# A change to a kernel

A Trainium2 kernel in raw Bass. Each change is traced through the code before it is run; then its result is given, and at the end why.

## The kernel

This version passes the check below. Parts that the changes do not touch are left out, as marked.

~~~python
from collections import namedtuple
from contextlib import ExitStack
import numpy as np
import concourse.bass as bass
from concourse import mybir
F32 = mybir.dt.float32
ALU = mybir.AluOpType
ACT = mybir.ActivationFunctionType
AX = mybir.AxisListType
P = 128
D = 128
B, S = 32, 64
NT = 8
HT = 4
GROUP = NT * P
NG = B * S // GROUP
HEADS, HD = 16, 8
E = 8
# ... lines 19 to 22 left out
INNER, WH = 1024, 64
# ... lines 24 to 67 left out
def lay_out(i):
# ... lines 69 to 72 left out
    def attention(name, wq, wk, wv, wo):
        small[name + "_wq"], small[name + "_wk"] = wq, wk
        small[name + "_wv"], small[name + "_wo"] = pair_columns(wv), wo
# ... lines 76 to 132 left out
    turned = w[:, :2 * INNER].reshape(D, 2 * HEADS, 2, 32)[:, :, ::-1].reshape(D, 2 * INNER)
# ... lines 134 to 148 left out
def signals(core, names):
    words = names.split()
    turns = core.turns
    first = turns.taken
    turns.taken += len(words)
    return namedtuple("Signals", words)(*core.halves[turns.half][first:turns.taken])
class Turns:
    half, taken = 1, 0
class Core:
    def __init__(self, nc, ctx, where, big):
        self.nc, self.ctx, self.where = nc, ctx, where
        self.halves = [[ctx.enter_context(nc.semaphore(f"signal_{h}_{i}")) for i in range(SIGNALS)]
# ... lines 161 to 163 left out
        self.big = {"L1_qkv": self.buf("L1_qkv", big["L1_qkv"])}
        layers = [[n for n in big if n[:3] == layer] for layer in ("L0f", "L1f", "L2f")]
        place = self.buf("experts_weights", [P, max(sum(big[n][1] for n in layer) for layer in layers)])
        for layer in layers:
            at = 0
            for n in layer:
# ... lines 170 to 175 stand in the diff
        self.hn = self.buf("hn", [P, NT, D])
        self.hT = self.buf("hT", [P, GROUP])
        self.ctx_tok = self.buf("ctx_tok", [P, NT, D])
        self.ctxT = self.buf("ctxT", [P, GROUP])
        self.q_apart = self.buf("q_apart", [P, NT, 2, 2, S])
# ... lines 181 to 190 stand in the diff
        self.decay3 = self.buf("decay3", [P, S])
        self.vx = self.buf("vx", [P, NT, 2, HEADS // 2, 2 * (HD + 1)])
        self.minus_half = self.buf("minus_half", [P, 2 * HEADS])
        self.q_of_h = self.buf("q_of_h", [P, 3 * D])
        self.v_of_h = self.buf("v_of_h", [P, D])
        self.counts = self.buf("counts", [P, E])
        self.tiny = self.buf("tiny", [P, NT, 16, E])
# ... lines 198 to 203 left out
        self.turns.half, self.turns.taken = 1 - self.turns.half, 0
# ... lines 205 to 207 left out
    def buf(self, name, shape):
        return self.ctx.enter_context(self.nc.sbuf_tensor(name, shape, F32))
    def w(self, name):
        at, n, rows = self.where[name]
        return self.small[0:rows, at:at + n]
    def room(self, k, n=1):
        return self.arena[:, k * 1024:(k + n) * 1024]
class SomeTiles(Core):
    def __init__(self, c, first, end):
        own, columns = slice(first, end), slice(first * P, end * P)
        self.nt, self.own_tiles = end - first, own
# ... lines 219 to 221 left out
        self.bias0, self.decay3, self.minus_half, self.counts = c.bias0, c.decay3, c.minus_half, c.counts
        self.scaled_bias, self.row_open, self.count_open = c.scaled_bias, c.row_open, c.count_open
# ... lines 224 to 231 stand in the diff
    ap = ap.unsqueeze(dim)
    shape = list(ap.shape)
    shape[dim] = n
    return ap.to_broadcast(shape)
def tok(t):
    return slice(t * P, (t + 1) * P)
# ... lines 238 to 241 left out
NORM = "stats moments square var_eps rstd scaled weighted ready "
def norm_vector(c, v, s, src, dst, kind="mean", weight=None, shift=None):
# ... lines 244 to 250 left out
    for t in range(c.nt):
# ... lines 252 to 257 left out
        if weight is not None:
            v.wait_ge(s.scaled, t + 1)
            v.tensor_tensor(dst[:, t], dst[:, t], weight, ALU.mult)\
                .then_inc(s.ready if shift is None else s.weighted, 1)
        if shift is not None:
            v.wait_ge(s.weighted, t + 1)
            v.tensor_tensor(dst[:, t], dst[:, t], shift, ALU.add).then_inc(s.ready, 1)
def norm_gpsimd(c, g, s, eps, kind="mean"):
    mean, var = c.moments[:, :, 0], c.moments[:, :, 1]
    g.wait_ge(s.moments, c.nt)
    if kind == "rms":
        g.tensor_tensor(c.rstd[:], mean, mean, ALU.mult).then_inc(s.square, 1)
        g.wait_ge(s.square, 1)
        g.tensor_tensor(c.rstd[:], c.rstd[:], var, ALU.add).then_inc(s.square, 1)
        g.wait_ge(s.square, 2)
        var = c.rstd[:]
# ... lines 274 to 283 stand in the diff
def turn_scalar(c, act, s, dst, half=0):
    for t in range(4 * half, 4 * half + 4):
        act.wait_ge(s.turned_ps, t + 1)
        act.copy(dst[:, tok(t)], c.ps[:, t % 4, 0:P]).then_inc(s.turned, 1)
def attention(c, n, keys_from="h", mode="plain", q_scale=1.0, exp_scale=1.0, bias=False,
# ... lines 289 to 299 stand in the diff
    if mode == "sparse":
        sp = signals(c, "row_starts top less_max summed candidates tau compared row_open open_ps count_open step "
                     "shifted_tau less_tau")
    kvT = c.hT if keys_from == "h" else c.ctxT
# ... lines 304 to 310 stand in the diff
    of_tiles = lambda half, k: c.tiny[:, 4 * half:4 * half + 4, 4 * k:4 * k + 4].rearrange("p t a b -> p t (a b)")
    sums, rms_of = (lambda t: of_tiles(t // 4, 0)[:, t % 4]), (lambda t: of_tiles(t // 4, 1)[:, t % 4])
    squares = lambda t: c.room(5)[:, (t % 4) * 256:(t % 4 + 1) * 256]
    scores_ps = lambda t: c.ps[:, 2 * (t % 2):2 * (t % 2) + 2].rearrange("p m n -> p (m n)")
    q_ps = lambda t: c.ps[:, 4 + t % 4, 0:P]
    k_ps = lambda t: c.ps[:, 4 + t % 4, P:2 * P]
    maps_ps = lambda t: c.ps[:, 4 + t % 4, 0:3 * D]
    maps = lambda t: c.room(3 + t % 4 // 2)[:, (t % 2) * 512:(t % 2) * 512 + 3 * D]
    o_ps = lambda t: c.ps[:, 6 + t % 2, 0:144]
    oT_ps = lambda t: c.ps[:, 6 + t % 2, 256:256 + P]
    y_ps = lambda t: c.ps[:, 6 + t % 2, 384:384 + P]
# ... lines 322 to 324 left out
    with nc.Block() as block:
        if loads:
            @block.sync
            def _(sp):
                for m in ("L1f_w1", "L1f_w2"):
                    sp.wait_ge(c.loaded[m], 16)
                for m in loads:
                    sp.dma_start(c.big[m][:], c.dram[m]).then_inc(c.loaded[m], 16)
        @block.tensor
# ... lines 334 to 340 stand in the diff
                    if t >= 4:
                        pe.wait_ge(s.qk_read, t - 3)
                    if mode == "latent":
# ... lines 344 to 429 left out
        def _(act):
# ... lines 431 to 443 left out
            def take_queries_and_keys(t):
                act.wait_ge(s.k_ps, t + 1)
                halves_of = lambda a: a.rearrange("p (m k) -> p m k", m=2)
                if bias:
                    if t == 0:
                        act.wait_ge(s.bias_scaled, 1)
                    for m in range(2):
                        for b in range(2):
                            last = act.activation(c.q_apart[part(b), t, m, b], q_ps(t)[part(b), part(m)],
                                                  ACT.Identity, bias=c.scaled_bias[part(b), m:m + 1],
                                                  scale=q_scale)
                    last.then_inc(s.q_ready, 1)
                    for m in range(2):
                        last = act.activation(kc[:, t, m], k_ps(t)[:, part(m)], ACT.Identity,
                                              bias=c.w(n + "_bk")[:, m:m + 1])
                    last.then_inc(s.qk_read, 1)
                    return
                for b in range(2):
                    own = c.q_apart[part(b), t, :, b]
                    if mode == "latent":
                        last = act.activation(own, halves_of(q_ps(t)[part(b)]), ACT.Identity,
                                              scale=c.w("L2a_qn")[part(b)])
# ... lines 466 to 487 left out
            def weights(k):
# ... lines 489 to 492 left out
                act.activation(buf(k), buf(k), ACT.Relu if mode == "sparse" else ACT.Exp,
                               scale=exp_scale).then_inc(s.probs_ready, 1)
            for k in range(nt + 3):
# ... lines 496 to 513 left out
                if k < nt and mode != "sparse":
                    weights(k)
        @block.gpsimd
        def _(g):
            c.begin(g)
# ... lines 519 to 525 stand in the diff
                row_starts = c.room(6)[:, 0:nt * HEADS * TOP]
                g.memset(row_starts, 1.0).then_inc(sp.row_starts, 1)
# ... lines 528 to 545 stand in the diff
                for t in tiles:
                    v.wait_ge(l.squared, t + 1)
                    v.tensor_reduce(sums(t), heads(squares(t)), AX.X, ALU.add).then_inc(l.sums, 1)
                mean, inv, work = (of_tiles(half, k) for k in range(3))
                v.wait_ge(l.sums, 4 * half + 4)
                v.tensor_scalar(mean, mean, 1.0 / HD, 1.1920929e-07, ALU.mult, ALU.add).then_inc(l.means, 1)
# ... lines 552 to 554 left out
                v.tensor_tensor(work, mean, inv, ALU.mult).then_inc(l.step, 1)
# ... lines 556 to 573 left out
            def shift(t):
# ... lines 575 to 588 left out
                src = ps
                if mode != "plain":
                    src = shaped
# ... lines 592 to 602 left out
            def add(t):
                x = c.h if rms else c.x
                v.wait_ge(s.y_ps, t + 1)
                v.tensor_tensor(x[:, t], x[:, t], y_ps(t), ALU.add).then_inc(s.y_added, 1)
                if out_bias:
                    v.wait_ge(s.y_added, t + 1)
                    v.tensor_tensor(x[:, t], x[:, t], c.w(n + "_bo"), ALU.add).then_inc(s.biased, 1)
            def less_threshold(t):
                shaped = buf(t).rearrange("p (h k) -> p h k", k=S)
                v.tensor_tensor(shaped, shaped, bcast(c.row_inv[:, t], 2, S), ALU.subtract)\
# ... lines 613 to 619 stand in the diff
                    else:
                        shift(k)
                if 0 <= k - 2 < nt:
# ... lines 623 to 635 stand in the diff
            last = v.max(out=top[:, HEADS * t + h], in_=z(t)[:, h * S:(h + 1) * S])
        last.then_inc(sp.top, 1)
    v.wait_ge(sp.top, c.nt)
    v.tensor_copy(of_head, top[:, :, 0]).then_inc(s.max_ready, 1)
    v.wait_ge(s.max_ready, 1)
    v.tensor_tensor(top, top, bcast(of_head, 2, TOP), ALU.subtract).then_inc(sp.less_max, 1)
# ... lines 642 to 668 left out
def sort_rows(c, v, step, t, z):
# ... lines 670 to 672 left out
    src, at = spare[1], 0
# ... lines 674 to 676 left out
    while k <= S:
        j = k // 2
        while j >= 1:
            dst = spare[at % 2]
# ... lines 681 to 690 left out
            src = dst
            j //= 2
        k *= 2
    sums = spare[at % 2]
    v.tensor_tensor_scan(sums, c.room(1), src, 0.0, ALU.mult, ALU.add).then_inc(step, 1)
    v.wait_ge(step, done + at + 1)
    v.scalar_tensor_tensor(out=shaped(src), in0=shaped(sums), scalar=-1.0,
# ... lines 698 to 700 left out
    v.tensor_reduce(c.row_inv[:, t], shaped(src), AX.X, ALU.max).then_inc(step, 1)
    v.wait_ge(step, done + at + 3)
# ... lines 703 to 711 stand in the diff
    vT = [c.room(2)[:, i * 512:(i + 1) * 512] for i in range(2)]
    score = c.room(3)[:, 0:512].rearrange("p (b m e) -> p b m e", b=2, e=32)
    score_ps = c.ps[:, 0:2, 0:256].rearrange("p b (m e) -> p b m e", e=32)
    row = c.tiny[:, 0].rearrange("p a b -> p (a b)")
# ... lines 716 to 719 left out
    with nc.Block() as block:
        @block.tensor
        def _(pe):
            pe.wait_ge(s.q_ready, 2)
# ... lines 724 to 748 left out
            last.then_inc(s.y_ps, 1)
        @block.scalar
        def _(act):
            for i, n in enumerate(SETS):
                act.activation(vT[i], c.ctxT[:], ACT.Identity, bias=c.w("L0x_bv" + n),
                               scale=c.w("L0x_wv" + n)).then_inc(s.v_ready, 1)
            act.wait_ge(s.shifted, 1)
            act.activation(score, score, ACT.Exp, scale=D ** -0.5).then_inc(s.exp_ready, 1)
            for m in range(4):
                act.wait_ge(s.turned_ps, m + 1)
                act.copy(blocks_of[:, m * 512:(m + 1) * 512], c.ps[:, 2 + m]).then_inc(s.turned, 1)
# ... lines 760 to 775 stand in the diff
                v.wait_ge(s.q_scaled, i + 1)
                v.tensor_tensor(q[i], q[i], bcast(c.w("L0x_bq" + n), 1, HT), ALU.add).then_inc(s.q_ready, 1)
            v.wait_ge(s.scores_ps, 1)
            v.tensor_reduce(stat(0), score_ps, AX.X, ALU.max).then_inc(s.max_ready, 1)
            v.wait_ge(s.max_ready, 1)
            v.tensor_tensor(score, score_ps, bcast(stat(0), 3, 32), ALU.subtract).then_inc(s.shifted, 1)
            v.wait_ge(s.exp_ready, 1)
# ... lines 783 to 793 left out
            v.wait_ge(s.y_ps, 1)
            y = c.att[:]
            v.scalar_tensor_tensor(out=y, in0=c.ps[:, 6].rearrange("p (t d) -> p t d", t=HT), scalar=2.0,
                                   in1=bcast(c.w("L0x_wp"), 1, HT), op0=ALU.mult, op1=ALU.mult)\
                .then_inc(s.doubled, 1)
            v.wait_ge(s.doubled, 1)
# ... lines 800 to 805 stand in the diff
    v.wait_ge(s.logits_ps, NT)
    v.tensor_copy(T[:, :, 0], c.ps[:, bank, 0:NT * E].rearrange("p (t e) -> p t e", t=NT))\
# ... lines 808 to 816 left out
def experts(c, n, top, gated):
# ... lines 818 to 827 stand in the diff
    tiles_of = lambda i: range(HT * (i // E), HT * (i // E) + HT)
    hidden = lambda i: c.room(2 * (i % 2), 2)[0:width].rearrange("p (c n) -> p c n", c=chunks)
    act_buf = lambda k: c.room(4)[0:width, (k % 2) * 512:(k % 2 + 1) * 512]
    T = c.tiny
    wT = c.room(5)[0:E]
    ps_small = 7
    with nc.Block() as block:
# ... lines 835 to 841 stand in the diff
                          c.w(n + ("_wr" if n == "L0f" else "_gate")), start=True, stop=True)\
                    .then_inc(s.logits_ps, 1)
            def up(i):
                tokens = c.hT[:, 512 * (i // E):512 * (i // E) + 512]
                for j in range(chunks):
# ... lines 847 to 849 left out
                    if gated:
                        for w, bank, sig in (("w1", 0, s.up_ps), ("w3", 2, s.gate_ps)):
                            if k >= 2:
                                pe.wait_ge(s.hidden_ready, k - 1)
# ... lines 854 to 900 left out
        def _(act):
            for half in range(2):
                turn_scalar(c, act, s, c.hT, half)
            def activate(i):
                for j in range(chunks):
# ... lines 906 to 911 left out
                    else:
# ... lines 913 to 919 left out
                        else:
                            act.activation(out, c.ps[:, k % 4], ACT.Gelu).then_inc(s.hidden_ready, 1)
# ... lines 922 to 925 left out
            if n == "L0f":
                for half in range(2):
                    act.wait_ge(s.wT_ps, 4 * half + 4)
                    act.copy(wT[:, half * 512:(half + 1) * 512], c.ps[0:E, 6 - half]).then_inc(s.wT_ready, 1)
            for i in range(1, PASSES):
                activate(i)
# ... lines 932 to 945 stand in the diff
                    norm_vector(c, v, r, c.h, c.hn, "mean", c.w(n + "_gamma"), c.w(n + "_beta"))
                v.tensor_tensor(c.x[:], c.x[:], c.h[:], ALU.add).then_inc(s.base, 1)
            route_vector(c, v, s, top, ps_small)
# ... lines 949 to 1006 left out
            if n == "L0f":
                v.wait_ge(s.rank_ps, NT)
                for t in range(NT):
                    v.tensor_tensor(c.x[:, t], c.x[:, t], c.ps[:, 7 - t // 4, tok(t % 4)], ALU.add)\
                        .then_inc(s.base, 1)
            if gated:
                hide(0)
            for i in range(PASSES):
                if gated and i + 1 < PASSES:
                    hide(i + 1)
                v.wait_ge(s.down_ps, i + 1)
                for q, t in enumerate(tiles_of(i)):
                    if i % E == 0:
                        v.wait_ge(s.base, t + 1 if n == "L0f" else 1)
                    else:
                        v.wait_ge(s.added, HT * (i - 1) + q + 1)
# ... lines 1023 to 1036 stand in the diff
    sines = lambda k: c.room((2, 8)[k])
    values = lambda t: c.room((3, 7)[t % 2])
# ... lines 1039 to 1041 left out
    with nc.Block() as block:
        @block.sync
        def _(sp):
            for m in ("L0f_w1", "L0f_w2"):
                sp.wait_ge(c.loaded[m], 16)
            for m in ("L1f_w1", "L1f_w2"):
                sp.dma_start(c.big[m][:], c.dram[m]).then_inc(c.loaded[m], 16)
# ... lines 1049 to 1055 stand in the diff
                if t > 0 or k > 0:
                    pe.wait_ge(s.by_sin, 2 * t + k)
                if t > 0:
                    pe.wait_ge(s.scored, t)
# ... lines 1060 to 1064 left out
                last.then_inc(s.plain_ps, 1)
# ... lines 1066 to 1131 left out
        def _(act):
            for half in range(NT // 4):
                turn_scalar(c, act, s, c.hT, half)
            for k in range(NT + 1):
# ... lines 1136 to 1146 left out
                for j in range(2):
                    act.wait_ge(s.probsT_ps, 2 * t + j + 1)
                    if t > 0:
                        act.wait_ge(s.o_ps, t)
                    act.copy(probsT[:, j * 512:(j + 1) * 512], c.ps[:, 4 + j]).then_inc(s.probsT_ready, 1)
                act.wait_ge(s.o_ps, t + 1)
                if t > 0:
                    act.wait_ge(s.mid_ps, t)
                for u in range(2):
                    act.copy(outT[:, u * 512:(u + 1) * 512], c.ps[:, 6 + u]).then_inc(s.o_ready, 1)
                act.wait_ge(s.mid_ps, t + 1)
                act.activation(c.oT[:, tok(t)], c.ps[:, 6, 0:P], ACT.Relu).then_inc(s.mid_ready, 1)
                act.wait_ge(s.y_ps, t + 1)
                act.copy(c.att[:, t], c.ps[:, 7, 0:P]).then_inc(s.y_ready, 1)
# ... lines 1161 to 1174 stand in the diff
                if t > 0:
                    v.wait_ge(s.scores_ps, t)
                    if k == 0:
                        v.wait_ge(s.q_rotated, t)
                v.tensor_tensor(cos(room), cos(banks(0)), bcast(c.w("rope_cos"), 1, 2 * CH), ALU.mult)\
                    .then_inc(s.by_cos, 1)
                v.tensor_tensor(cos(sines(k)), cos(banks(2)), bcast(c.w("rope_sin"), 1, 2 * CH), ALU.mult)\
                    .then_inc(s.by_sin, 1)
                if k == 1:
                    v.wait_ge(s.by_cos, 2 * t + 2)
                    v.wait_ge(s.by_sin, 2 * t + 2)
                    v.tensor_tensor(roomk, roomk, sines(1), ALU.add).then_inc(s.k_rotated, 1)
            def soften(t):
                v.wait_ge(s.scores_ps, t + 1)
                if t > 0:
                    v.wait_ge(s.probsT_ps, 2 * t)
                v.tensor_tensor(cos(probs), cos(banks(0)), bcast(c.w("causal"), 1, HEADS), ALU.add)\
                    .then_inc(s.scored, 1)
                v.wait_ge(s.scored, t + 1)
                v.tensor_reduce(c.row_max[:, t], cos(probs), AX.X, ALU.max).then_inc(s.max_ready, 1)
                v.wait_ge(s.max_ready, t + 1)
                v.tensor_tensor(cos(probs), cos(probs), bcast(c.row_max[:, t], 2, S), ALU.subtract)\
                    .then_inc(s.shifted, 1)
                v.wait_ge(s.exp_ready, t + 1)
                v.tensor_reduce(c.row_max[:, t], cos(probs), AX.X, ALU.add).then_inc(s.sum_ready, 1)
                v.wait_ge(s.sum_ready, t + 1)
                v.reciprocal(c.row_inv[:, t], c.row_max[:, t]).then_inc(s.inv_ready, 1)
# ... lines 1202 to 1221 stand in the diff
    H4, W = 4, 32
    T = lambda i: c.tiny[:, :, i, 0:H4]
    gates = c.tiny[:, :, 0]
# ... lines 1225 to 1228 left out
    stats = c.room(6)[:, 0:NT * H4 * 6].rearrange("p (t h k) -> p t h k", t=NT, k=6)
    moments = c.room(6)[:, 512:512 + NT * H4 * 2].rearrange("p (t h k) -> p t h k", t=NT, k=2)
    eps = c.room(6)[:, 768:768 + NT * H4].rearrange("p (t h) -> p t h", t=NT)
    rstd = c.room(6)[:, 896:896 + NT * H4].rearrange("p (t h) -> p t h", t=NT)
    hs = c.att[:].rearrange("p t (h d) -> p t h d", d=W)
    values = c.room(7, 2).rearrange("p (t b d) -> p t b d", t=NT, b=2)
    with nc.Block() as block:
        @block.sync
        def _(sp):
            for b in range(2):
                for u in range(2):
                    sp.dma_start(values[part(u), :, b], c.context[c.group, part(b), c.own_tiles]).then_inc(s.values, 16)
# ... lines 1241 to 1247 stand in the diff
                    last = pe.matmul(c.ps[:, 7, t * 8:t * 8 + 8], src[:, tok(t)], c.w(f"L2x_g{m}"),
                                     start=(m == 0), stop=(m == 2))
                last.then_inc(s.gates_ps, 1)
            pe.wait_ge(s.turned, NT)
# ... lines 1252 to 1258 left out
            pe.wait_ge(s.log_f, 1)
# ... lines 1260 to 1289 left out
        def _(act):
            for half in range(2):
                turn_scalar(c, act, s, c.hT, half)
            act.wait_ge(s.magnitude, 1)
            act.activation(T(1), T(1), ACT.Exp).then_inc(s.exp_ready, 1)
            act.wait_ge(s.exp_ready, 1)
            act.activation(T(1), T(1), ACT.Ln, bias=1.0).then_inc(s.log_ready, 1)
            act.wait_ge(s.shifted, 1)
            act.activation(weights, weights, ACT.Exp).then_inc(s.weights_ready, 1)
            act.wait_ge(s.top, 1)
            act.activation(T(7), T(6), ACT.Exp, scale=-1.0).then_inc(s.floor_exp, 1)
            for k in range(4):
                act.wait_ge(s.CT_ps, k + 1)
                act.copy(CT[:, k * 512:(k + 1) * 512], c.ps[:, 4 + k]).then_inc(s.CT_ready, 1)
# ... lines 1304 to 1318 stand in the diff
            v.wait_ge(s.gates_ready, 1)
            forget, enter = gates[:, :, 4:8], gates[:, :, 0:4]
            v.scalar_tensor_tensor(out=T(1), in0=forget, scalar=-1.0, in1=forget, op0=ALU.mult, op1=ALU.min)\
                .then_inc(s.magnitude, 1)
            v.tensor_scalar(T(2), forget, 0.0, None, ALU.min).then_inc(s.floor, 1)
            v.wait_ge(s.floor, 1)
            v.wait_ge(s.log_ready, 1)
            v.tensor_tensor(T(3), T(2), T(1), ALU.subtract).then_inc(s.log_f, 1)
# ... lines 1327 to 1329 left out
            v.tensor_tensor(T(4), enter, T(13), ALU.subtract).then_inc(s.input, 1)
# ... lines 1331 to 1377 left out
            for t in range(NT):
                for h in range(H4):
                    v.wait_ge(s.head_stats, t * H4 + h + 1)
                    v.bn_aggr(moments[:, t, h], stats[:, t, h]).then_inc(s.head_moments, 1)
# ... lines 1382 to 1387 left out
            for t in range(NT):
                last = v.tensor_tensor(hs[:, t], hs[:, t], bcast(rstd[:, t], 2, W), ALU.mult)
            last.then_inc(s.scaled_heads, 1)
            v.wait_ge(s.scaled_heads, 1)
# ... lines 1392 to 1397 stand in the diff
    s = signals(c, NORM + TURN + "logits_ps logits_ready top_ready less_max exps total inv prob "
                "two eps_added eps_inv factor up_ps hidden_ready down_ps y_ready added")
    T = c.tiny
    hidden = c.room(0, 2).rearrange("p (c n) -> p c n", c=HC)
    with nc.Block() as block:
        @block.tensor
        def _(pe):
            turn_tensor(c, pe, s.ready, s, c.hn)
            for t in range(HT):
                pe.wait_ge(s.turned, t + 1)
                pe.matmul(c.ps[:, 7, t * E:(t + 1) * E], c.hT[:, tok(t)], c.w("L3f_gate"), start=True,
                          stop=True).then_inc(s.logits_ps, 1)
            for j in range(HC):
                pe.matmul(c.ps[:, j], c.w("L3f_up")[:, j * P:(j + 1) * P], c.hT[:], start=True,
                          stop=True).then_inc(s.up_ps, 1)
            pe.wait_ge(s.hidden_ready, HC)
            for t in range(HT):
                for j in range(HC):
                    last = pe.matmul(c.ps[:, 4, tok(t)], hidden[:, j, tok(t)],
                                     c.w("L3f_down")[:, j * D:(j + 1) * D], start=(j == 0), stop=(j == HC - 1))
                last.then_inc(s.down_ps, 1)
        @block.scalar
        def _(act):
            turn_scalar(c, act, s, c.hT)
            act.wait_ge(s.less_max, 1)
            act.activation(T[:, :, 2], T[:, :, 2], ACT.Exp).then_inc(s.exps, 1)
            for j in range(HC):
                act.wait_ge(s.up_ps, j + 1)
                act.activation(hidden[:, j], c.ps[:, j], ACT.Silu).then_inc(s.hidden_ready, 1)
        @block.gpsimd
        def _(g):
            c.begin(g)
            norm_gpsimd(c, g, s, 1e-6, "rms")
# ... lines 1431 to 1464 left out
    c.turns.half = 1
# ... lines 1466 to 1468 left out
        def _(sp):
            sp.dma_start(c.small[:], dram_small).then_inc(s.small, 16)
            sp.dma_start(c.big["L1_qkv"][:], dram_big["L1_qkv"]).then_inc(c.loaded["L1_qkv"], 16)
        @block.gpsimd
        def _(g):
            g.memset(c.minus_half[:], -0.5).then_inc(s.constants, 1)
            g.memset(c.counts[:], 0.0).then_inc(s.constants, 1)
            g.memset(c.q_apart[:].rearrange("p t m b q -> p (t m b q)"), 0.0).then_inc(s.constants, 1)
            g.memset(c.vx[:].rearrange("p t b j n -> p (t b j n)"), 0.0).then_inc(s.constants, 1)
            g.wait_ge(s.constants, 4)
            for u in range(2):
                g.memset(c.vx[part(u)].rearrange("p t b j n -> p (t b j) n")[:, :, u * 9 + HD], 1.0)\
                    .then_inc(s.constants, 1)
        @block.tensor
        def _(pe):
            pe.wait_ge(s.small, 16)
            for k in range(S):
                for b in range(2):
                    last = pe.matmul(c.ps[part(b), k // 16, (k % 16) * 32:(k % 16) * 32 + 17],
                                     c.w("distance_onehot")[:, 63 - k:127 - k], c.w("distance_table"),
                                     start=True, stop=True)
            last.then_inc(s.tables_ps, 1)
            for i, (a, b) in enumerate((("dq", "uq"), ("dkv", "uk"), ("kr", "qr"), ("dkv", "uv"))):
                last = pe.matmul(c.ps[:, 4, i * P:(i + 1) * P], c.w("L2a_" + a), c.w("L2a_" + b),
                                 start=True, stop=True)
            last.then_inc(s.maps_ps, 1)
        @block.vector
        def _(v):
            v.wait_ge(s.tables_ps, 1)
            table = c.ps[:, 0:4].rearrange("p b (k n) -> p b k n", n=32)
            by_head = c.bias0[:].rearrange("p (h k) -> p h k", k=S)
            for q in range(4):
                v.tensor_copy(by_head[:, :, q * 16:(q + 1) * 16].rearrange("p h k -> p k h"),
                              table[:, q, :, 0:HEADS])
                v.tensor_copy(c.decay3[:, q * 16:(q + 1) * 16], table[:, q, :, HEADS])
            v.wait_ge(s.maps_ps, 1)
            for i in range(3):
                v.tensor_tensor(c.q_of_h[:, i * D:(i + 1) * D], c.ps[:, 4, i * P:(i + 1) * P],
                                c.w("head_block"), ALU.mult)
            v.tensor_tensor(c.v_of_h[:], c.ps[:, 4, 3 * P:4 * P], c.w("head_block_pairs"), ALU.mult)\
                .then_inc(s.maps, 1)
def load_group(c, x_dram, ctx_dram, big_dram, i):
# ... lines 1511 to 1516 stand in the diff
            sp.dma_start(c.x[:], x_dram[i]).then_inc(s.x, 16)
            sp.dma_start(c.ctx_tok[:], ctx_dram[i]).then_inc(s.ctx, 16)
            sp.dma_start(c.big["L0f_w1"][:], big_dram["L0f_w1"]).then_inc(c.loaded["L0f_w1"], 16)
            sp.dma_start(c.big["L0f_w2"][:], big_dram["L0f_w2"]).then_inc(c.loaded["L0f_w2"], 16)
            sp.wait_ge(s.x, 16)
            sp.wait_ge(s.ctx, 16)
        @block.tensor
        def _(pe):
            pe.wait_ge(s.ctx, 16)
            for t in range(NT):
                pe.transpose(c.ps[:, t // 4, tok(t % 4)], c.ctx_tok[:, t], c.w("ident")).then_inc(s.ctxT_ps, 1)
        @block.scalar
        def _(act):
            act.wait_ge(s.ctxT_ps, NT)
            for k in range(NT // 4):
                act.copy(c.ctxT[:, k * 512:(k + 1) * 512], c.ps[:, k]).then_inc(s.ctxT, 1)
# ... lines 1533 to 1538 stand in the diff
    s = signals(c, "out")
    with nc.Block() as block:
        @block.sync
        def _(sp):
            sp.dma_start(out_dram[i], c.x[:]).then_inc(s.out, 16)
            sp.wait_ge(s.out, 16)
        @block.gpsimd
        def _(g):
            c.begin(g)
# ... lines 1548 to 1551 left out
        def _(g):
            c.begin(g)
            for s in c.per_group:
                g.sem_clear(s)
def by_halves(c, sub_layer, *options):
    for k in range(NT // HT):
        sub_layer(SomeTiles(c, k * HT, (k + 1) * HT), *options)
STAGES = {
# ... lines 1560 to 1563 left out
    "L1x": lambda c: attention(c, "L1x", "ctx", exp_scale=HD ** -0.5),
    "L1f": lambda c: experts(c, "L1f", 1, False),
    "L2a": lambda c: attention(c, "L2a", mode="latent", exp_scale=HD ** -0.5, loads=("L2f_w1", "L2f_w3", "L2f_w2")),
# ... lines 1567 to 1573 stand in the diff
def decoder(nc, x, context, small, big, out, where, stages=tuple(STAGES), groups=NG):
    with ExitStack() as ctx:
        c = Core(nc, ctx, where, {n: a.shape for n, a in big.items()})
        c.dram = big
        c.loaded = {n: ctx.enter_context(nc.semaphore("loaded_" + n)) for n in big}
# ... lines 1579 to 1604 left out
~~~

## The check

Each version is built for the chip and then run in the instruction-level simulator with its race detector on. The run must end, and the outputs must be finite and agree with the reference within bounds. A version can fail by a data race, a semaphore race, a deadlock, NaN or inf, wrong values, a read of memory that it has not written, or a refusal by the build. The simulator fills memory that was never written with NaN and refuses most reads of bytes that still belong to an earlier tile.

## Change 1, to the kernel above

~~~diff
--- before.py
+++ after.py
@@ -170,6 +170,7 @@
                 rows, cols = big[n]
                 self.big[n] = place[0:rows, at:at + cols]
                 at += cols
+        self.experts_place = place
         self.nt, self.own_tiles = NT, slice(0, NT)
         self.x = self.buf("x", [P, NT, D])
         self.h = self.buf("h", [P, NT, D])
@@ -181,10 +182,10 @@
         self.scaled_bias = self.buf("scaled_bias", [P, 2])
         self.oT = self.buf("oT", [P, GROUP])
         self.att = self.buf("att", [P, NT, D])
-        self.stats = self.buf("stats_buf", [P, NT, 6])
-        self.moments = self.buf("moments_buf", [P, NT, 2])
-        self.var_eps = self.buf("var_eps_buf", [P, NT])
-        self.rstd = self.buf("rstd_buf", [P, NT])
+        self.norm_places = [(self.buf(f"stats_{k}", [P, NT, 6]), self.buf(f"moments_{k}", [P, NT, 2]),
+                             self.buf(f"var_eps_{k}", [P, NT]), self.buf(f"rstd_{k}", [P, NT]))
+                            for k in range(2)]
+        self.stats, self.moments, self.var_eps, self.rstd = self.norm_places[0]
         self.row_max = self.buf("row_max", [P, NT, HEADS])
         self.row_inv = self.buf("row_inv", [P, NT, HEADS])
         self.bias0 = self.buf("bias0", [P, HEADS * S])
@@ -224,8 +225,8 @@
         self.x, self.h, self.hn, self.att = c.x[:, own], c.h[:, own], c.hn[:, own], c.att[:, own]
         self.ctx_tok, self.vx, self.q_apart = c.ctx_tok[:, own], c.vx[:, own], c.q_apart[:, own]
         self.hT, self.ctxT, self.oT = c.hT[:, columns], c.ctxT[:, columns], c.oT[:, columns]
-        self.stats, self.moments = c.stats[:, own], c.moments[:, own]
-        self.var_eps, self.rstd = c.var_eps[:, own], c.rstd[:, own]
+        self.norm_places = [[a[:, own] for a in places] for places in c.norm_places]
+        self.stats, self.moments, self.var_eps, self.rstd = self.norm_places[0]
         self.row_max, self.row_inv = c.row_max[:, own], c.row_inv[:, own]
         self.tiny, self.index = c.tiny[:, own], c.index[:, own]
 def bcast(ap, dim, n):
@@ -274,10 +275,33 @@
     g.tensor_scalar(c.var_eps[:], var, eps, None, ALU.add).then_inc(s.var_eps, 1)
     g.wait_ge(s.var_eps, 1)
     g.tensor_tensor(c.rstd[:], c.var_eps[:], c.minus_half[:, 0:c.nt], ALU.pow).then_inc(s.rstd, 1)
+UNIT_NORM = "stats moments var_eps rstd normed"
+def unit_norm(c, k):
+    places = c.norm_places[k]
+    names = ["stats_of", "moments_of", "var_eps_of", "rstd_of"] + UNIT_NORM.split()
+    return namedtuple("UnitNorm", names)(*places, *signals(c, UNIT_NORM))
+def measure(v, m, src, u, n=1):
+    for t in range(u * n, u * n + n):
+        v.bn_stats(m.stats_of[:, t], src[:, t]).then_inc(m.stats, 1)
+    for t in range(u * n, u * n + n):
+        v.wait_ge(m.stats, t + 1)
+        v.bn_aggr(m.moments_of[:, t], m.stats_of[:, t]).then_inc(m.moments, 1)
+def invert(c, g, m, u, n=1):
+    own = slice(u * n, u * n + n)
+    g.wait_ge(m.moments, u * n + n)
+    g.tensor_scalar(m.var_eps_of[:, own], m.moments_of[:, own, 1], 1e-5, None, ALU.add).then_inc(m.var_eps, 1)
+    g.wait_ge(m.var_eps, u + 1)
+    g.tensor_tensor(m.rstd_of[:, own], m.var_eps_of[:, own], c.minus_half[:, 0:n], ALU.pow).then_inc(m.rstd, 1)
+def scale(v, m, src, dst, u, n=1):
+    v.wait_ge(m.rstd, u + 1)
+    for t in range(u * n, u * n + n):
+        v.tensor_scalar(dst[:, t], src[:, t], m.moments_of[:, t, 0:1], m.rstd_of[:, t:t + 1],
+                        ALU.subtract, ALU.mult).then_inc(m.normed, 1)
 TURN = "turned_ps turned "
 def turn_tensor(c, pe, ready, s, src, half=0, bank_free=None):
     for t in range(4 * half, 4 * half + 4):
-        pe.wait_ge(ready, t + 1)
+        if ready is not None:
+            pe.wait_ge(ready, t + 1)
         if half > 0:
             pe.wait_ge(bank_free, t - 3)
         pe.transpose(c.ps[:, t % 4, 0:P], src[:, t], c.w("ident")).then_inc(s.turned_ps, 1)
@@ -289,11 +313,13 @@
               out_bias=False, rms=False, loads=()):
     nc, nt = c.nc, c.nt
     c.turn_over()
-    s = signals(c, NORM + TURN + "k_ps v_ps q_ready kx_ready vx_ready scores_ps factored scored "
+    s = signals(c, TURN + "k_ps v_ps q_ready kx_ready vx_ready scores_ps factored scored "
                 "max_ready shifted probs_ready probsT_ps probsT_ready o_ps inv_ready att_ready oT_ps "
                 "oT_ready y_ps y_added biased values_read qk_read bias_scaled")
     if rms:
         r = signals(c, NORM)
+    else:
+        following = unit_norm(c, 1)
     if mode == "latent":
         l = signals(c, "maps_ps copied squared sums means root step q_normed k_normed k_weighted "
                     "keys_ready")
@@ -304,7 +330,9 @@
     kc = c.room(2)[:, 0:nt * P].rearrange("p (t m k) -> p t m k", t=nt, m=2)
     kx = lambda t: c.room(t % 2)
     if mode == "sparse":
-        buf = lambda t: c.room((3, 4, 5, 8)[t])
+        places = [c.room(k) for k in (3, 4, 5, 8)]
+        places += [c.experts_place[:, k * 1024:(k + 1) * 1024] for k in range(nt - 4)]
+        buf = lambda t: places[t]
     else:
         buf = lambda t: c.room(3 + t % 3)
     probsT = lambda t: c.room(6 + t % 2)
@@ -334,7 +362,7 @@
         def _(pe):
             for half in range(nt // 4):
                 tiles = range(4 * half, 4 * half + 4)
-                turn_tensor(c, pe, r.ready if rms else s.ready, s, c.hn if rms else c.h, half,
+                turn_tensor(c, pe, r.ready if rms else None, s, c.hn if rms else c.h, half,
                             s.values_read)
                 for t in tiles:
                     pe.wait_ge(s.turned, t + 1)
@@ -519,7 +547,6 @@
             if bias:
                 g.tensor_scalar(c.scaled_bias[:], c.w(n + "_bq"), q_scale, None, ALU.mult)\
                     .then_inc(s.bias_scaled, 1)
-            norm_gpsimd(c, g, s, 1e-5)
             if rms:
                 norm_gpsimd(c, g, r, 1e-6, "rms")
             if mode == "sparse":
@@ -528,18 +555,22 @@
                 g.wait_ge(sp.row_starts, 1)
                 g.memset(row_starts.rearrange("p (r k) -> p r k", k=TOP)[:, :, 0], 0.0)\
                     .then_inc(sp.row_starts, 1)
-            for t in range(nt):
+            def spread_keys(t):
                 g.wait_ge(s.qk_read, t + 1)
                 if t >= 2:
                     g.wait_ge(s.scores_ps, t - 1)
                 g.tensor_tensor(kx(t).rearrange("p (m h k) -> p m h k", m=2, k=S), bcast(kc[:, t], 2, HEADS // 2),
                                 bcast(bcast(c.w("head_of_row"), 2, S), 1, 2), ALU.mult)\
                     .then_inc(s.kx_ready, 1)
+            lag = nt if mode == "sparse" else 4
+            for k in range(nt + lag):
+                if k < nt:
+                    spread_keys(k)
+                if not rms and 0 <= k - lag < nt:
+                    invert(c, g, following, k - lag)
         @block.vector
         def _(v):
-            norm_vector(c, v, s, c.x, c.h)
             if rms:
-                v.wait_ge(s.ready, nt)
                 norm_vector(c, v, r, c.h, c.hn, "rms", c.w(n + "_n1"))
             for half in range(nt // 4 if mode == "latent" else 0):
                 tiles = range(4 * half, 4 * half + 4)
@@ -613,7 +644,7 @@
                     .then_inc(sp.less_tau, 1)
             if mode == "sparse":
                 thresholds(c, v, s, sp, buf)
-            for k in range(nt + 3):
+            for k in range(nt + 4):
                 if k < nt:
                     if mode == "sparse":
                         less_threshold(k)
@@ -623,13 +654,18 @@
                     normalise(k - 2)
                 if 0 <= k - 3 < nt:
                     add(k - 3)
+                    if not rms:
+                        v.wait_ge(s.biased if out_bias else s.y_added, k - 2)
+                        measure(v, following, c.x, k - 3)
+                if not rms and 0 <= k - 4 < nt:
+                    scale(v, following, c.x, c.h, k - 4)
 def thresholds(c, v, s, sp, z):
     by_row = lambda a: a.rearrange("p (r k) -> p r k", k=TOP)
     count = c.nt * HEADS * TOP
-    top, sums = by_row(c.room(2)[:, 512:512 + count]), by_row(c.room(0)[:, 0:count])
+    top, sums = by_row(c.room(7)[:, 0:count]), by_row(c.room(0)[:, 0:count])
     of_head = c.row_max[:].rearrange("p t h -> p (t h)")
     tau = c.row_inv[:].rearrange("p t h -> p (t h)")
-    open_rows = c.tiny[:, 0, 0:8].rearrange("p a b -> p (a b)")
+    open_rows = c.tiny[:, 0].rearrange("p a b -> p (a b)")
     for t in range(c.nt):
         v.wait_ge(s.scored, t + 1)
         for h in range(HEADS):
@@ -703,9 +739,10 @@
 def channel_attention(c):
     nc = c.nc
     c.turn_over()
-    s = signals(c, NORM + "q_scaled q_ready k_scaled k_ready v_ready scores_ps max_ready shifted "
+    s = signals(c, "q_scaled q_ready k_scaled k_ready v_ready scores_ps max_ready shifted "
                 "exp_ready sum_ready inv_ready weights_ready spread turned_ps turned y_ps doubled summed "
                 "biased")
+    following = unit_norm(c, 1)
     SETS = "gl"
     q = [c.room(0)[:, i * 512:(i + 1) * 512].rearrange("p (t d) -> p t d", t=HT) for i in range(2)]
     k = [c.room(1)[:, i * 512:(i + 1) * 512].rearrange("p (t d) -> p t d", t=HT) for i in range(2)]
@@ -760,16 +797,14 @@
         @block.gpsimd
         def _(g):
             c.begin(g)
-            norm_gpsimd(c, g, s, 1e-5)
             for i, n in enumerate(SETS):
                 g.tensor_tensor(k[i], c.ctx_tok[:], bcast(c.w("L0x_wk" + n), 1, HT), ALU.mult)\
                     .then_inc(s.k_scaled, 1)
                 g.wait_ge(s.k_scaled, i + 1)
                 g.tensor_tensor(k[i], k[i], bcast(c.w("L0x_bk" + n), 1, HT), ALU.add).then_inc(s.k_ready, 1)
+            invert(c, g, following, 0, HT)
         @block.vector
         def _(v):
-            norm_vector(c, v, s, c.x, c.h)
-            v.wait_ge(s.ready, HT)
             for i, n in enumerate(SETS):
                 v.tensor_tensor(q[i], c.h[:], bcast(c.w("L0x_wq" + n), 1, HT), ALU.mult)\
                     .then_inc(s.q_scaled, 1)
@@ -800,6 +835,9 @@
             v.tensor_tensor(c.x[:], c.x[:], y, ALU.add).then_inc(s.summed, 1)
             v.wait_ge(s.summed, 1)
             v.tensor_tensor(c.x[:], c.x[:], bcast(c.w("L0x_bp"), 1, HT), ALU.add).then_inc(s.biased, 1)
+            v.wait_ge(s.biased, 1)
+            measure(v, following, c.x, 0, HT)
+            scale(v, following, c.x, c.h, 0, HT)
 ROUTE = "logits_ps logits_ready top_ready index_ready index_f gap gap_exp denominator first second "
 def route_vector(c, v, s, top, bank):
     T = c.tiny
@@ -818,10 +856,11 @@
     nc = c.nc
     twice = n != "L0f"
     c.turn_over()
-    s = signals(c, NORM + TURN + ROUTE + "up_ps gate_ps hidden_ready activated down_ps added base "
+    s = signals(c, TURN + ROUTE + "up_ps gate_ps hidden_ready activated down_ps added base "
                 "total prob onehot rank_ps ranked kept counted picked weights_ready wT_ps wT_ready counts_ps")
     if twice:
         r = signals(c, NORM)
+    following = unit_norm(c, 1)
     src = c.hn if twice else c.h
     chunks, width = (I2C, IC) if gated else (HC, P)
     PASSES = 2 * E
@@ -835,7 +874,7 @@
         @block.tensor
         def _(pe):
             for half in range(2):
-                turn_tensor(c, pe, (r if twice else s).ready, s, src, half, s.turned)
+                turn_tensor(c, pe, r.ready if twice else None, s, src, half, s.turned)
             for t in range(NT):
                 pe.wait_ge(s.turned, t + 1)
                 pe.matmul(c.ps[:, ps_small, t * E:(t + 1) * E], c.hT[:, tok(t)],
@@ -932,14 +971,13 @@
         @block.gpsimd
         def _(g):
             c.begin(g)
-            norm_gpsimd(c, g, s, 1e-5)
             if twice:
                 norm_gpsimd(c, g, r, 1e-6 if gated else 1e-5, "rms" if gated else "mean")
+            for half in range(2):
+                invert(c, g, following, half, HT)
         @block.vector
         def _(v):
-            norm_vector(c, v, s, c.x, c.h)
             if twice:
-                v.wait_ge(s.ready, NT)
                 if gated:
                     norm_vector(c, v, r, c.h, c.hn, "rms", c.w(n + "_rms"))
                 else:
@@ -1023,14 +1061,19 @@
                     v.scalar_tensor_tensor(out=c.x[:, t], in0=c.ps[:, 4 + i % 2, tok(q)],
                                            scalar=T[:, t, 3, (i % E):(i % E) + 1], in1=c.x[:, t], op0=ALU.mult,
                                            op1=ALU.add).then_inc(s.added, 1)
+                if i % E == E - 1:
+                    v.wait_ge(s.added, HT * (i + 1))
+                    measure(v, following, c.x, i // E, HT)
+                if i in (E, PASSES - 1):
+                    scale(v, following, c.x, c.h, i // E - (i == E), HT)
 def rotary_attention(c):
     nc = c.nc
     n = "L1a"
     c.turn_over()
-    s = signals(c, NORM + TURN + "plain_ps turned_cols_ps by_cos by_sin q_rotated k_rotated v_ps v_ready scores_ps "
+    s = signals(c, TURN + "plain_ps turned_cols_ps by_cos by_sin q_rotated k_rotated v_ps v_ready scores_ps "
                 "scored max_ready shifted exp_ready sum_ready inv_ready probs_ready probsT_ps "
-                "probsT_ready o_ps o_ready mid_ps mid_ready y_ps y_ready added")
-    r = signals(c, NORM)
+                "probsT_ready o_ps o_ready mid_ps mid_ready y_ps y_ready weighted added")
+    own, following = unit_norm(c, 0), unit_norm(c, 1)
     w = c.big["L1_qkv"]
     CH = INNER // P
     roomq, roomk = c.room(0), c.room(1)
@@ -1049,7 +1092,7 @@
         @block.tensor
         def _(pe):
             for half in range(NT // 4):
-                turn_tensor(c, pe, s.ready, s, c.h, half, s.turned)
+                turn_tensor(c, pe, None, s, c.h, half, s.turned)
             pe.wait_ge(s.turned, NT)
             pe.wait_ge(c.loaded["L1_qkv"], 16)
             def project(t, k):
@@ -1161,14 +1204,16 @@
         @block.gpsimd
         def _(g):
             c.begin(g)
-            norm_gpsimd(c, g, s, 1e-5)
-            for k in range(NT):
-                g.wait_ge(s.by_sin, 2 * k + 1)
-                g.tensor_tensor(roomq, roomq, sines(0), ALU.add).then_inc(s.q_rotated, 1)
-            norm_gpsimd(c, g, r, 1e-5)
+            for k in range(NT + 4):
+                if k < NT:
+                    g.wait_ge(s.by_sin, 2 * k + 1)
+                    g.tensor_tensor(roomq, roomq, sines(0), ALU.add).then_inc(s.q_rotated, 1)
+                if 0 <= k - 2 < NT:
+                    invert(c, g, own, k - 2)
+                if 0 <= k - 3 < NT:
+                    invert(c, g, following, k - 3)
         @block.vector
         def _(v):
-            norm_vector(c, v, s, c.x, c.h)
             def rotate(t, k):
                 room = (roomq, roomk)[k]
                 v.wait_ge(s.plain_ps, 2 * t + k + 1)
@@ -1202,20 +1247,31 @@
                 v.wait_ge(s.inv_ready, t + 1)
                 v.tensor_tensor(cos(probs), cos(probs), bcast(c.row_inv[:, t], 2, S), ALU.mult)\
                     .then_inc(s.probs_ready, 1)
-            for t in range(NT + 1):
-                if t > 0:
-                    soften(t - 1)
-                if t < NT:
-                    rotate(t, 0)
-                    rotate(t, 1)
-            v.wait_ge(s.y_ready, NT)
-            norm_vector(c, v, r, c.att, c.hn, "mean", c.w("L1_gamma"))
-            v.wait_ge(r.ready, NT)
-            v.tensor_tensor(c.x[:], c.x[:], c.hn[:], ALU.add).then_inc(s.added, 1)
+            for k in range(NT + 5):
+                if 0 <= k - 1 < NT:
+                    soften(k - 1)
+                if k < NT:
+                    rotate(k, 0)
+                    rotate(k, 1)
+                if 0 <= k - 2 < NT:
+                    v.wait_ge(s.y_ready, k - 1)
+                    measure(v, own, c.att, k - 2)
+                t = k - 3
+                if 0 <= t < NT:
+                    scale(v, own, c.att, c.hn, t)
+                    v.wait_ge(own.normed, t + 1)
+                    v.tensor_tensor(c.hn[:, t], c.hn[:, t], c.w("L1_gamma"), ALU.mult).then_inc(s.weighted, 1)
+                    v.wait_ge(s.weighted, t + 1)
+                    v.tensor_tensor(c.x[:, t], c.x[:, t], c.hn[:, t], ALU.add).then_inc(s.added, 1)
+                    v.wait_ge(s.added, t + 1)
+                    measure(v, following, c.x, t)
+                if 0 <= k - 4 < NT:
+                    scale(v, following, c.x, c.h, k - 4)
 def matrix_lstm(c):
     nc = c.nc
     c.turn_over()
-    s = signals(c, NORM + TURN + "gates_ps gates_ready magnitude exp_ready log_ready floor log_f "
+    following = unit_norm(c, 1)
+    s = signals(c, TURN + "gates_ps gates_ready magnitude exp_ready log_ready floor log_f "
                 "decay_ps decay input spread level_ps masked max_ready shifted weights_ready top floor_exp "
                 "qk_ps qk_weighted sum_ready absolute least eps_added inv_ready CT_ps CT_ready o_ps normed "
                 "values head_stats head_moments head_eps head_rstd centred scaled_heads gained added")
@@ -1241,7 +1297,7 @@
         @block.tensor
         def _(pe):
             for half in range(2):
-                turn_tensor(c, pe, s.ready, s, c.h, half, s.turned)
+                turn_tensor(c, pe, None, s, c.h, half, s.turned)
             for t in range(NT):
                 pe.wait_ge(s.turned, t + 1)
                 for m, src in enumerate((c.hT, c.ctxT, c.ctxT)):
@@ -1304,15 +1360,14 @@
         @block.gpsimd
         def _(g):
             c.begin(g)
-            norm_gpsimd(c, g, s, 1e-5)
             g.wait_ge(s.head_moments, NT * H4)
             g.tensor_scalar(eps, moments[:, :, :, 1], 1e-6, None, ALU.add).then_inc(s.head_eps, 1)
             g.wait_ge(s.head_eps, 1)
             g.tensor_tensor(rstd, eps, c.minus_half[:, 0:NT * H4].rearrange("p (t h) -> p t h", t=NT),
                             ALU.pow).then_inc(s.head_rstd, 1)
+            invert(c, g, following, 0, NT)
         @block.vector
         def _(v):
-            norm_vector(c, v, s, c.x, c.h)
             v.wait_ge(s.gates_ps, NT)
             v.tensor_tensor(gates, c.ps[:, 7, 0:NT * 8].rearrange("p (t n) -> p t n", t=NT),
                             bcast(c.w("L2x_gb"), 1, NT), ALU.add).then_inc(s.gates_ready, 1)
@@ -1392,6 +1447,9 @@
             v.tensor_tensor(c.att[:], c.att[:], bcast(c.w("L2x_on"), 1, NT), ALU.mult).then_inc(s.gained, 1)
             v.wait_ge(s.gained, 1)
             v.tensor_tensor(c.x[:], c.x[:], c.att[:], ALU.add).then_inc(s.added, 1)
+            v.wait_ge(s.added, 1)
+            measure(v, following, c.x, 0, NT)
+            scale(v, following, c.x, c.h, 0, NT)
 def gated_mlp(c):
     nc = c.nc
     c.turn_over()
@@ -1511,6 +1569,7 @@
     nc = c.nc
     c.turn_over()
     s = signals(c, "x ctx ctxT_ps ctxT")
+    following = unit_norm(c, 1)
     with nc.Block() as block:
         @block.sync
         def _(sp):
@@ -1533,6 +1592,12 @@
         @block.gpsimd
         def _(g):
             c.begin(g)
+            invert(c, g, following, 0, NT)
+        @block.vector
+        def _(v):
+            v.wait_ge(s.x, 16)
+            measure(v, following, c.x, 0, NT)
+            scale(v, following, c.x, c.h, 0, NT)
 def store_group(c, out_dram, i):
     nc = c.nc
     c.turn_over()
@@ -1567,7 +1632,7 @@
     "L2x": matrix_lstm,
     "L2f": lambda c: experts(c, "L2f", 2, True),
     "L3a": lambda c: attention(c, "L3a", mode="decay", exp_scale=HD ** -0.5, out_bias=True),
-    "L3x": lambda c: by_halves(c, attention, "L3x", "ctx", "sparse", HD ** -0.5, 1.0, True, True),
+    "L3x": lambda c: attention(c, "L3x", "ctx", mode="sparse", q_scale=HD ** -0.5, bias=True, out_bias=True),
     "L3f": lambda c: (attention(c, "L3f", mode="causal", exp_scale=HD ** -0.5, rms=True),
                       by_halves(c, gated_mlp)),
 }
~~~

### Trace

1. Hunks in order.
 - `experts_place` names the shared expert-weight buffer.
 - `norm_places` makes two sets of stats, moments, var_eps and rstd; set 0 keeps the old names.
 - `SomeTiles` slices both sets.
 - New `unit_norm`, `measure`, `invert`, `scale`; `turn_tensor` accepts `ready=None`.
 - `attention` loses its opening norm and, unless `rms`, gains a per-tile closing norm x→h. Sparse `buf` gets four places in `experts_place`; the gpsimd loop becomes `nt + lag` trips.
 - `thresholds` moves `top` to room 7 and widens `open_rows`.
 - `channel_attention`, `experts`, `rotary_attention` and `matrix_lstm` move the norm to their end; `load_group` gains one.
 - L3x runs once with nt=8 instead of by halves.

2. Does c.h exist before its first reader? `load_group` adds `v.wait_ge(s.x, 16)`, then `measure`, `scale` into c.h for all 8 tiles, so the first stage has it. `channel_attention`, `experts`, `rotary_attention`, `matrix_lstm` and non-rms attention each end with a scale of every tile. L3f (rms) reads the h that L3x wrote. The removed norms all used 1e-5, as `invert` does. The cross-block read with `ready=None` relies on the end of the Block, as `c.ctxT` already does: ACT writes it in `load_group` and later blocks read it. No stage is left without a producer.

3. Are the helper counts right? With n=8, u=0: eight `bn_stats` raise `stats` to 8; each `bn_aggr` waits t+1; `moments` reaches 8. `invert` waits 8, raises `var_eps` to 1, waits `u + 1`=1, raises `rstd` to 1; `scale` waits 1. With n=1, u=5: `moments` 6, `var_eps` 6, `rstd` 6. With n=4, u=1: `moments` 8, `var_eps` 2, `rstd` 2. Scalars are `moments_of[:, t, 0:1]` and `rstd_of[:, t:t + 1]`, both [P,1] fp32 in SBUF. The gpsimd `ALU.pow` has the same form as before, with n of the 32 columns of `minus_half`. Same-engine read-after-write on VectorE needs a semaphore, as the Trainium skill's VectorE page warns; `v.wait_ge(m.stats, t + 1)` and the trip through `rstd` supply them.

4. Non-sparse attention, can it deadlock? Vector trip k: shift(k), normalise(k-2), add(k-3), measure(k-3), scale(k-4). Gpsimd trip k: `spread_keys(k)`, then `invert(k-4)`. First use: `invert(0)` at k=4 follows `spread_keys(4)`, which shift(4) already requires on vector before scale(0). `spread_keys(5)` is held until `moments` 1, from vector trip 3, after add(0). Add(0) needs y_ps 1. Could the tensor queue ask for kx(5) before y(0)? Vector at trip 3 has done only shift(3), and `kx` has two slots (`scores_ps, t - 1`). The tensor loop is left out, but its old partner `add(k - 3)` sat three trips behind, leaving kx(4) already spread ahead of `invert(0)`. Last: k=11 gives `invert(7)`, and vector trip 11 gives scale(7). `range(nt + 4)` reaches it.

5. Is scale(t) writing c.h a race with the transposes? y_ps(t) is incremented by a tensor instruction issued after all transposes in that queue; the skill's TensorE page says matmuls start and complete in program order, and add(t) waits on y_ps. Bias: `v.wait_ge(s.biased ..., k - 2)` is tile k-3 plus one. Correct value.

6. Experts. PASSES=16, HT=4. i=7: `added` 32, measure u=0 on tiles 0–3. i=8: scale u = 1-1 = 0. i=15: `added` 64, measure u=1, scale u=1-0=1. Gpsimd has only two inverts left, in that order. Does c.h get overwritten before `v.tensor_tensor(c.x[:], c.x[:], c.h[:], ALU.add)` reads it? That add raises `base`, waited at i=0. For `twice`, `r` uses set 0 and `following` set 1, so they share no bytes.

7. Rotary. Vector trip 2: soften(1), rotate(2), wait `y_ready` 1. The ACT loop is `range(NT + 1)` with its copy for tile t one trip late; if its trip 1 begins with exp(0), that needs soften(0), already done in trip 1. Gpsimd trip 2: by_sin 5 from rotate(2,0), then `invert(own, 0)`. Vector trip 3: rotate(3), measure own(1), scale own(0) on rstd 1, gamma, add, measure following(0). Gpsimd trip 3: by_sin 7, invert own(1), invert following(0). Trip 4: scale following(0). Last: gpsimd k=10 inverts following(7); vector k=11 scales it. `y_ready` at k=9 is 8. Each gpsimd wait refers to a vector trip no later than its own, so no cycle is visible.

8. Sparse L3x with nt=8. `kc` now fills room 2 (8·128=1024), which is why `top` leaves it. If TOP is 8, as `v.max` output suggests, count is 8·16·8=1024, exactly one room for `top`, `sums` and `row_starts`. Room 7's other printed user is probsT(odd). ACT fills that after probs, hence after `less_threshold` and so after `thresholds`. Room 0 holds kx(even); `thresholds` waits for all 8 `scored` before `sums`. `open_rows` needs 128 values and `tiny[:, 0]` holds 16·8=128. `of_head` flattens 8·16=128.

9. Is `experts_place` free and large enough? L2f weights are loaded in L2a and consumed in L2f; the next load into it is in `load_group`. L3a and L3x pass no `loads`. Needed: 4096 columns. The size lines are left out; L0f w1 with E=8 experts and, if `HC` is 4 (from gated_mlp's banks 0..HC-1 and 4), 8·4·128=4096 columns for w1 alone. Sufficient on that reading.

10. Sparse gpsimd: lag is nt, so all eight `spread_keys` precede `invert(0)`; needed because nothing is added until all tiles are thresholded. The q_ps bank reuse for t≥4 waits `qk_read` t-3, and the bias path increments it after both reads. PE half 1 waits `values_read`, already exercised at nt=8 by other modes.

11. Semaphores and space. Attention drops 8 names for 5; rotary drops 16 for 11; experts, lstm and channel also shrink. Set 1 adds 80 floats, 320 bytes per partition. One fewer `turn_over` in L3x flips the parity of their count; whether this is harmless depends on the group loop, which is left out. Scratch in the hidden middle of `thresholds` and in `sort_rows` is unprinted, so whether it overlaps `sums` cannot be judged.

12. Weighing: no printed line fails. The riskiest access is sparse scratch at nt=8, especially the place in `experts_place` and `top` in room 7; the first is closed by the load order, the second by the wait on `s.scored` before `v.max` and by the probs order afterwards. The remaining risk lies in left-out lines. The forecast is a pass.

Verdict before the run: it passes the check (chance of passing: 77 in 100).

### Result

The version passed the check.

## Why change 1 passed

A near version deadlocked:

~~~text
DeadlockException: Deadlock detected!
simulate(): machine quiescent with 30 timeline(s) still parked — deadlock:
  core 0 I-10263: parked on SemWait { wait: SyncWait { sync_type: semaphore, id: 107, ant_name: Some("signal_0_7"), wait_mode: sem_ge_imm, wait_value: Some(6), wait_reg: None }, receive_overhead_ns: 8 }
  core 0 I-10365: parked on SemWait { wait: SyncWait { sync_type: semaphore, id: 127, ant_name: Some("signal_0_27"), wait_mode: sem_ge_imm, wait_value: Some(1), wait_reg: None }, receive_overhead_ns: 35 }
[cut]
~~~

From that version to this one:

~~~diff
--- before.py
+++ after.py
@@ -563,9 +563,10 @@
                                 bcast(bcast(c.w("head_of_row"), 2, S), 1, 2), ALU.mult)\
                     .then_inc(s.kx_ready, 1)
-            for k in range(nt + 4):
+            lag = nt if mode == "sparse" else 4
+            for k in range(nt + lag):
                 if k < nt:
                     spread_keys(k)
-                if not rms and 0 <= k - 4 < nt:
-                    invert(c, g, following, k - 4)
+                if not rms and 0 <= k - lag < nt:
+                    invert(c, g, following, k - lag)
         @block.vector
         def _(v):
~~~

The easiest place to break is the order on the gpsimd queue in sparse mode at nt = 8. The rule comes from the code: an `invert` queued ahead of a `spread_keys` must not need a result that depends on that `spread_keys`. Vector calls `thresholds(c, v, s, sp, buf)` before its tile loop, and it waits `v.wait_ge(s.scored, t + 1)` for all eight tiles, so `measure` of tile 0 follows every score.

With a lag of 4, gpsimd reaches `invert(0)` right after `spread_keys(4)`. Counting names in `signals`, `signal_0_27` is `moments` and `signal_0_7` is `scores_ps`. The message shows waits for `moments` 1 and `scores_ps` 6: `invert(0)`, and a wait for tile 5's scores, likely on the way to `scored`. Tile 5's keys come from `spread_keys(5)`, which stands behind `invert(0)`. The circle closes.

`lag = nt if mode == "sparse" else 4` puts all eight `spread_keys` first; the last waits for `qk_read` 8 and `scores_ps` 6, and neither needs an `invert`. In the other modes vector adds tile 0 at trip 3, before all scores exist, so a lag of 4 suffices there.

The trace in hindsight. Step 10 decided it: "all eight `spread_keys` precede `invert(0)`; needed because nothing is added until all tiles are thresholded". That is the cycle in the near version's message. Step 8 guessed that TOP is 8 and took the order of probsT after probs from unprinted ACT lines. Step 9 guessed HC as 4 for the width of `experts_place`. Step 11 left the scratch in `thresholds` and `sort_rows` open. The pass shows that none of these made the check fail on this input; it does not print the guessed values, and no run on a chip is shown.

To carry over. When per-tile work is queued behind a producer loop with a fixed lag, check every mode for a stage that waits for all the producer's tiles and on which that work depends, and make the lag cover all the producer's trips there.
